# A change to a kernel

A Trainium2 kernel in raw Bass. Each change is traced through the code before it is run; then its result is given, and at the end why.

## The inputs

The reference program's inputs, by name, type and shape:

~~~text
x: float32 [8, 256, 128]
ctx_1024: float32 [8, 1601, 128]
g_xattn: float32 [1]
g_ffn: float32 [1]
L0_xattn_Wq: float32 [128, 128]
L0_xattn_bq: float32 [128]
L0_xattn_Wo: float32 [128, 128]
L0_xattn_bo: float32 [128]
L0_ffn_router_w: float32 [64, 128]
L0_ffn_e_bias: float32 [64]
L0_ffn_Wg: float32 [64, 128, 64]
L0_ffn_Wu: float32 [64, 128, 64]
L0_ffn_Wd: float32 [64, 64, 128]
L0_ffn_SWg: float32 [128, 128]
L0_ffn_SWu: float32 [128, 128]
L0_ffn_SWd: float32 [128, 128]
~~~

## The kernel

This version passes the check below. Parts that the changes do not touch are left out, as marked.

~~~python
from contextlib import ExitStack
import concourse.bass as bass
from concourse import mybir
F32 = mybir.dt.float32
F32R = mybir.dt.float32r
BF16 = mybir.dt.bfloat16
ALU = mybir.AluOpType
ACT = mybir.ActivationFunctionType
AX = mybir.AxisListType
P = 128
HEADS, E = 16, 8
QUAD = 4
# ... lines 13 to 17 left out
SLOTS = [(0, 0, 0), (8, 0, 1), (16, 0, 2), (24, 1, 0), (40, 1, 1), (48, 2, 0)]
# ... lines 19 to 21 left out
def build(nc, x, ctx, g_x, g_f, Wq, bq, Wo, bo, router_w, e_bias, Wg, Wu, Wd, SWg, SWu, SWd, out):
    B, L, D = x.shape
    S = ctx.shape[1]
    NE, _, I = Wg.shape
    T = B * L // P
    ST = -(-S // P)
    LAST = S - (ST - 1) * P
    CH = 4 * P
    SC = -(-S // CH)
    SPAD = ST * P
    NQ = B * HEADS // QUAD
    QPB = HEADS // QUAD
    SCALE = float(E) ** -0.5
    assert D == P and HEADS * E == P and L == 2 * P and QPB == SLOTS4 and ST % 2 == 1
    k_parts = nc.dram_tensor("k_parts", [3, B, P, SPAD], BF16).ap()
    q_parts = nc.dram_tensor("q_parts", [3, P, B * L], BF16).ap()
    with ExitStack() as top:
        def sb(name, shape, dt=F32, where=top):
            return where.enter_context(nc.sbuf_tensor(name, shape, dt))
        def sem(name):
            return top.enter_context(nc.semaphore(name))
        ps = top.enter_context(nc.psum_tensor("ps", [P, 8, CH], F32))
# ... lines 44 to 46 left out
        rwT = sb("rwT", [P, NE])
        bo_b = sb("bo_b", [P, P])
        eb_b = sb("eb_b", [P, NE])
        gates = sb("gates", [P, 2])
        tanh_g = sb("tanh_g", [P, 2])
# ... lines 52 to 54 left out
        o_sb = sb("o_sb", [P, NQ, L])
        UNITS = NE * I // P
        wg_sb = sb("wg_sb", [P, 2, UNITS + 1, P], F32R)
        sel = sb("sel", [P, UNITS, P], F32R)
        x_tiles = sb("x_tiles", [P, T, D])
        quad_loaded, ones_set = [sem(f"quad_loaded{i}") for i in range(SLOTS4)], sem("ones_set")
        x_loaded = sem("x_loaded")
        folded = lambda a: a.rearrange("(c two) (i g a) d -> c (two i) g a d", two=2, g=QUAD, a=P // E)
        v = dict(locals())
        with ExitStack() as held:
# ... lines 65 to 70 stand in the diff
def load_slot_rows(sp, v, b, i, slot):
    kst, qst, L, S, quad_loaded = v["kst"], v["qst"], v["L"], v["S"], v["quad_loaded"]
    base, kp, qp = SLOTS[slot]
    for j in range(2):
        r = 64 * j + base
        kd = v["k_parts"][kp, bass.ds(b, 1), :, 0:S].rearrange("a p s -> (a p) s")
        kd = kd.rearrange("(h e) s -> e h s", e=E)[:, QUAD * i + j:QUAD * i + j + 3:2, :]
        sp.dma_start(kst[r:r + E, i, :, 0:S], kd).then_inc(quad_loaded[i], 16)
        qd = v["q_parts"][qp, :, bass.ds(b * L, L)]
        qd = qd.rearrange("(h e) l -> e h l", e=E)[:, QUAD * i + j:QUAD * i + j + 3:2, :]
        sp.dma_start(qst[r:r + E, i, :, j * L:(j + 1) * L], qd).then_inc(quad_loaded[i], 16)
def project(nc, v):
    top, sem = v["top"], v["sem"]
    ps, ident, wqT, woT, rwT = v["ps"], v["ident"], v["wqT"], v["woT"], v["rwT"]
    stats, moments, rstd = v["stats"], v["moments"], v["rstd"]
    B, L, D, S, T, ST, LAST, CH, SC = (v[n] for n in ("B", "L", "D", "S", "T", "ST", "LAST", "CH", "SC"))
    k_parts, q_parts, NE = v["k_parts"], v["q_parts"], v["NE"]
    v_sb = v["v_sb"]
    with ExitStack() as local:
        def sb(name, shape, dt=F32):
            return local.enter_context(nc.sbuf_tensor(name, shape, dt))
# ... lines 92 to 95 left out
        xn = room[:, 0:T * D].rearrange("p (t d) -> p t d", d=D)
# ... lines 97 to 99 left out
        turned, full, rest = (room[:, at:at + 2 * CH].rearrange("p (s n) -> p s n", s=2)
                              for at in range(T * D + 16 * D, T * D + 16 * D + 6 * CH, 2 * CH))
        ones_row = room[0:SHIFT_ROWS, T * D + 16 * D + 6 * CH:T * D + 16 * D + 6 * CH + v["SPAD"] // 2].bitcast(BF16)
        x_sb = sb("x_sb", [P, T, D])
        NPART = 5
        parts = sb("parts", [P, NPART, 3, CH], BF16)
        loaded_w, loaded_bq, loaded_small, loaded_x = (
            sem("loaded_w"), sem("loaded_bq"), sem("loaded_small"), sem("loaded_x"))
        loaded_ctx = [sem(f"loaded_ctx{i}") for i in range(RING)]
        parts_out = [sem(f"parts_out{i}") for i in range(NPART)]
        operands_zero, ones_set = sem("operands_zero"), v["ones_set"]
        ident_made, ident_ready = sem("ident_made"), sem("ident_ready")
        w_turned, w_ready = sem("w_turned"), sem("w_ready")
        stat_done, mean_done, var_ready, std_ready, rstd_ready, xn_ready = (
            sem(n) for n in ("stat_done", "mean_done", "var_ready", "std_ready", "rstd_ready", "xn_ready"))
        chunk_turned, chunk_ready = sem("chunk_turned"), sem("chunk_ready")
        k_done, k_saved, v_done, v_saved = sem("k_done"), sem("k_saved"), sem("v_done"), sem("v_saved")
        part1, rest1, part2, part3 = sem("part1"), sem("rest1"), sem("part2"), sem("part3")
        tanh_done = v["tanh_done"] = sem("tanh_done")
        chunks = [("k", b, c) for b in range(B) for c in range(SC)]
        chunks[2 * SC:2 * SC] = [("q", 0, c) for c in range(B * L // CH)]
# ... lines 121 to 137 left out
        FIRST_LOAD = 2 * SC + B * L // CH + 1
        LOADS, OVER = 2 * len(SLOTS), len(chunks) - FIRST_LOAD - 3
        def parts_leave(sp, n):
            kind, b, c = chunks[n]
            w = width(kind, c)
            to = k_parts[:, b, :, c * CH:c * CH + w] if kind == "k" else q_parts[:, :, c * CH:c * CH + w]
            sp.wait_ge(part3, n + 1)
            sp.dma_start(to.rearrange("t p s -> p t s"), parts[:, n % NPART, :, 0:w]).then_inc(parts_out[n % NPART], 16)
        with nc.Block() as block:
            @block.sync
            def _(sp):
                def load_chunk(n):
# ... lines 150 to 155 left out
                    first = c * CH
# ... lines 157 to 160 left out
                    if whole < len(tiles(kind, c)):
                        sp.dma_start(raw(n)[0:LAST, whole, :], v["ctx"][b, first + whole * P:S, :])\
# ... lines 163 to 166 left out
                sp.dma_start(w_raw[0:NE, 2, :], v["router_w"]).then_inc(loaded_w, 16)
# ... lines 168 to 177 left out
                sp.dma_start(v["eb_b"][:, :], row(v["e_bias"]).to_broadcast((P, NE))).then_inc(loaded_small, 16)
                sp.dma_start(v["gates"][:, 0:1], row(v["g_x"]).to_broadcast((P, 1))).then_inc(loaded_small, 16)
                sp.dma_start(v["gates"][:, 1:2], row(v["g_f"]).to_broadcast((P, 1))).then_inc(loaded_small, 16)
                for n, (kind, b, c) in enumerate(chunks):
# ... lines 182 to 185 left out
                    if n == 4:
                        sp.wait_ge(operands_zero, 3)
                        for j in range(2):
# ... lines 189 to 191 left out
                            sp.dma_start(v["kst"][r:r + SHIFT_ROWS, :, :, :].rearrange("r i p s -> r (i p) s"), ones)\
# ... lines 193 to 197 left out
                    if FIRST_LOAD <= n < FIRST_LOAD + OVER:
                        for at in range(LOADS * (n - FIRST_LOAD) // OVER, LOADS * (n - FIRST_LOAD + 1) // OVER):
                            load_slot_rows(sp, v, 0, at // len(SLOTS), at % len(SLOTS))
# ... lines 201 to 204 left out
            def _(pool):
# ... lines 206 to 209 left out
                nc.gpsimd.memset(v["kst"][:, :, :, :].rearrange("p i a s -> p (i a s)").bitcast(F32), 0.0)\
                  .then_inc(operands_zero, 1)
                nc.gpsimd.memset(v["qst"][:, :, :, :].rearrange("p i a s -> p (i a s)").bitcast(F32), 0.0)\
# ... lines 213 to 220 left out
            def _(pe):
                pe.wait_ge(ident_ready, 1)
                pe.wait_ge(loaded_w, 3 * 16)
                for i, n in enumerate((P, P, NE)):
                    last = nc.tensor.transpose(ps[:, 7, i * P:i * P + n], w_raw[0:n, i, :], ident[0:n, 0:n])
                last.then_inc(w_turned, 1)
                pe.wait_ge(w_ready, 1)
                def turn(n):
# ... lines 229 to 235 left out
                    for i, r in tiles(kind, c):
                        src = raw(n)[0:r, i, :] if kind == "k" else xn[:, 4 * c + i, :]
                        last = nc.tensor.transpose(ps[:, n % 2, i * P:i * P + r], src, ident[0:r, 0:r])
                    last.then_inc(chunk_turned, 1)
                turn(0)
                values = 0
                for n, (kind, b, c) in enumerate(chunks):
# ... lines 243 to 246 left out
                        pe.wait_ge(k_saved, n - 1)
                    w = width(kind, c)
                    nc.tensor.matmul(ps[:, 2 + n % 2, 0:w], wqT[:, :], turned[:, n % 2, 0:w], start=True, stop=True)\
                      .then_inc(k_done, 1)
                    if kind == "k":
                        if values >= 1:
                            pe.wait_ge(v_saved, sum(1 for ch in chunks[:max(n - 1, 0)] if ch[0] == "k"))
                        for i, r in tiles(kind, c):
                            last = nc.tensor.matmul(ps[0:r, 4 + n % 2, i * P:(i + 1) * P],
# ... lines 256 to 261 stand in the diff
                for i, (dst, n) in enumerate(((wqT, P), (woT, P), (rwT, NE))):
                    last = nc.scalar.activation(dst[:, :], ps[:, 7, i * P:i * P + n], ACT.Copy)
                last.then_inc(w_ready, 1)
                def copy_turned(n):
                    w = width(chunks[n][0], chunks[n][2])
                    act.wait_ge(chunk_turned, n + 1)
                    if n >= 2:
                        act.wait_ge(k_done, n - 1)
                        vals = sum(1 for ch in chunks[:n - 1] if ch[0] == "k")
                        act.wait_ge(v_done, vals)
                    nc.scalar.activation(turned[:, n % 2, 0:w], ps[:, n % 2, 0:w], ACT.Copy).then_inc(chunk_ready, 1)
                def second(n):
                    w = width(chunks[n][0], chunks[n][2])
                    act.wait_ge(rest1, n + 1)
                    nc.scalar.activation(parts[:, n % NPART, 1, 0:w], rest[:, n % 2, 0:w], ACT.Copy).then_inc(part2, 1)
                copy_turned(0)
                copy_turned(1)
                for n, (kind, b, c) in enumerate(chunks):
# ... lines 280 to 283 left out
                    nc.scalar.activation(parts[:, n % NPART, 0, 0:w], full[:, s, 0:w], ACT.Copy).then_inc(part1, 1)
# ... lines 285 to 288 left out
                    if n == STATS_AT:
                        act.wait_ge(var_ready, 1)
                        nc.scalar.activation(rstd[:, :], rstd[:, :], ACT.Sqrt).then_inc(std_ready, 1)
                second(len(chunks) - 1)
                act.wait_ge(loaded_small, 4 * 16)
                nc.scalar.activation(v["tanh_g"][:, :], v["gates"][:, :], ACT.Tanh).then_inc(tanh_done, 1)
            @block.vector
            def _(dve):
# ... lines 297 to 305 left out
                for n, (kind, b, c) in enumerate(chunks):
# ... lines 307 to 316 left out
                    if n == STATS_AT + 2:
# ... lines 318 to 320 left out
                        for t in range(T):
                            nc.vector.tensor_scalar(xn[:, t, :], x_sb[:, t, :], moments[:, t, 0:1], rstd[:, t:t + 1],
# ... lines 323 to 330 left out
                    if kind == "k":
                        values += 1
                        dve.wait_ge(v_done, values)
                        whole = sum(1 for _, r in tiles(kind, c) if r == P)
                        if whole:
                            bias = bq_b[:, :].rearrange("p (a n) -> p a n", a=1).to_broadcast((P, whole, P))
                            last = nc.vector.tensor_tensor(
                                v_sb[:, b, 4 * c:4 * c + whole, :],
                                ps[:, 4 + s, 0:whole * P].rearrange("p (t n) -> p t n", n=P), bias, ALU.add)
                        if whole < len(tiles(kind, c)):
                            last = nc.vector.tensor_tensor(v_sb[0:LAST, b, ST - 1, :],
                                                           ps[0:LAST, 4 + s, whole * P:(whole + 1) * P],
# ... lines 343 to 348 stand in the diff
    k_parts, q_parts, SPAD = v["k_parts"], v["q_parts"], v["SPAD"]
    LT = L // P
    MAXES = QUAD * LT * SC
    BM, NM, BO = 4, 3, 7
    TURN_AT = 3
    PLACE_AT = TURN_AT + 2
    TURN_CHUNKS = MAXES * (TURN_AT + 1) // ST
    BT = BM + TURN_CHUNKS % NM
    assert (MAXES + 1) % NM == 0
    def bank(k):
        return BM + (k + (k >= TURN_CHUNKS)) % NM
    LOADS = 2 * 2 * len(SLOTS) * 16
    with ExitStack() as local:
        def sb(name, shape, dt=F32):
            return local.enter_context(nc.sbuf_tensor(name, shape, dt))
        kst, qst = v["kst"], v["qst"]
# ... lines 365 to 371 stand in the diff
        mpad = sb("mpad", [P, LT, 2, P])
        quad_loaded, wg_sb, UNITS = v["quad_loaded"], v["wg_sb"], v["UNITS"]
# ... lines 374 to 380 stand in the diff
        scores_ready, probs_ready, probs_free, out_free = (
            sem("scores_ready"), sem("probs_ready"), sem("probs_free"), sem("out_free"))
        def rows(t):
            return LAST if t == ST - 1 else P
        def chunk_list(t):
            return range(MAXES * t // ST, MAXES * (t + 1) // ST)
        with nc.Block() as block:
            @block.sync
            def _(sp):
                for i in range(2, SLOTS4):
                    for slot in range(len(SLOTS)):
                        load_slot_rows(sp, v, 0, i, slot)
                for c in range(v["T"] // QUAD):
                    for g in range(QUAD):
                        sp.dma_start(v["x_tiles"][:, QUAD * c + g, :], v["folded"](v["x"])[c, :, g, :, :])\
                          .then_inc(v["x_loaded"], 16)
                with sp.Fori(1, B) as b:
                    for i in range(SLOTS4):
                        sp.wait_ge(out_free, SLOTS4 * b + i - 1)
                        for slot in range(len(SLOTS)):
                            load_slot_rows(sp, v, b, i, slot)
            @block.gpsimd
            def _(pool):
# ... lines 404 to 409 left out
                def cut_weights(first, units, done):
                    hi, lo = (wg_sb[:, part, bass.ds(first, units), :].rearrange("h u c -> h (u c)")
                              for part in range(2))
# ... lines 413 to 420 left out
                with pool.Fori(0, B) as b:
                    for i in range(SLOTS4):
# ... lines 423 to 427 left out
                        src = v_sb[:, bass.ds(b, 1), :, QUAD * E * i:QUAD * E * (i + 1)]\
# ... lines 429 to 434 left out
                        for j in range(2):
                            r = 64 * j + SHIFT_ROW
                            nc.gpsimd.memset(qst[r:r + SHIFT_ROWS, (i + 2) % SLOTS4, :, :], 0.0)\
                              .then_inc(shift_cleared, 1)
                        pool.wait_ge(shift_cleared, 2 * q + 2)
                        if i == 2:
                            cut_weights(4 * b, 4, b + 1)
                pool.wait_ge(bo_scaled, 1)
                pool.wait_ge(v["x_loaded"], 16 * v["T"])
                bias = v["bo_b"][:, :].rearrange("p (a d) -> p a d", a=1).to_broadcast((P, v["T"], P))
                nc.gpsimd.tensor_tensor(v["x_tiles"][:, :, :], v["x_tiles"][:, :, :], bias, ALU.add)\
                  .then_inc(x_biased, 1)
# ... lines 447 to 455 stand in the diff
                        pe.wait_ge(shift_placed, 2 * (SLOTS4 * b + i - 1) + 2)
# ... lines 457 to 465 stand in the diff
                        pe.wait_ge(max_free, MAXES * (q + 1) + TURN_CHUNKS - NM + 1)
                    for p in range(2):
                        for lt in range(LT):
                            last = nc.tensor.transpose(ps[:, BT, p * L + lt * P:p * L + (lt + 1) * P],
                                                       mpad[:, lt, p, :], ident[:, :])
                    last.then_inc(negmax_turned, 1)
                def score(b, i, t, between):
                    n = ST * (SLOTS4 * b + i) + t
                    s = (i + t) % 2
# ... lines 475 to 479 left out
                    for p in range(2):
                        last = nc.tensor.matmul(ps[0:m, 2 * s + p, :], kst[:, i, p, t * P:t * P + m],
                                                qst[:, i, p, :], start=True, stop=True)
                        if p == 0:
                            between()
                    last.then_inc(scores_ready, 1)
                def weigh(b, i, t, between):
# ... lines 487 to 493 left out
                    for g in range(QUAD):
                        p, j = g // 2, g % 2
                        last = nc.tensor.matmul(ps[32 * g:32 * g + E + 1, BO, 0:L],
                                                vq[0:m, i % 2, t, g, :],
                                                probs[0:m, (i * ST + t) % PROBS, p, j * L:(j + 1) * L],
                                                start=(t == 0), stop=(t == ST - 1))
                        if g < QUAD - 1:
                            between(g)
                    last.then_inc(probs_free, 1)
                def batch(b, last_batch):
                    for i in range(SLOTS4):
                        for t in range(ST):
                            bm, im = (b, i + 2) if i + 2 < SLOTS4 else (b + 1, i + 2 - SLOTS4)
                            maxima = not (last_batch and i + 2 >= SLOTS4)
                            if maxima and t == 0:
                                pe.wait_ge(quad_loaded[im], LOADS * (bm + 1))
# ... lines 510 to 516 left out
                            if i2 < SLOTS4:
                                score(b, i2, t2, lambda: None)
                            elif not last_batch:
                                score(b + 1, 0, t2, lambda: None)
                            next_chunk()
                            weigh(b, i, t, lambda g: next_chunk() if g in (0, 2) else None)
                            for k in ks:
                                max_chunk(bm, im, k)
                            if t == TURN_AT and not (last_batch and i + 1 >= SLOTS4):
                                turn_maxima(SLOTS4 * b + i + 1, not (last_batch and i + 2 >= SLOTS4))
# ... lines 527 to 533 stand in the diff
                score(0, 0, 0, lambda: None)
                score(0, 0, 1, lambda: None)
                with pe.Fori(0, B - 1) as b:
                    batch(b, False)
                batch(B - 1, True)
            @block.scalar
            def _(act):
                def place(q, i):
                    act.wait_ge(negmax_turned, q + 1)
                    for j in range(2):
                        r = 64 * j + SHIFT_ROW
                        nc.scalar.activation(qst[r:r + SHIFT_ROWS, i, :, j * L:(j + 1) * L],
                                             ps[r:r + SHIFT_ROWS, BT, :].rearrange("r (p l) -> r p l", p=2), ACT.Copy)\
# ... lines 547 to 558 left out
                place(0, 0)
                with act.Fori(0, B - 1) as b:
                    batch(b, False)
                batch(B - 1, True)
            @block.vector
            def _(dve):
                nc.vector.memset(mpad[:, :, :, :], 0.0).then_inc(max_split, 1)
                nc.vector.memset(ps[:, BO, :], 0.0).then_inc(out_free, 2)
                dve.wait_ge(v["tanh_done"], 1)
                nc.vector.tensor_scalar(v["bo_b"][:, :], v["bo_b"][:, :], v["tanh_g"][:, 0:1], None, ALU.mult)\
# ... lines 569 to 579 stand in the diff
                    if step == 0:
                        dve.wait_ge(max_free, MAXES * (q + 1))
                        nc.vector.tensor_reduce(negm[:, :], mx[:, i % 2, :, :], AX.X, ALU.max, negate=True)\
                           .then_inc(max_taken, 1)
                    elif step == 1:
                        dve.wait_ge(max_taken, q + 1)
                        nc.vector.tensor_copy(negm1[:, :], negm[:, :]).then_inc(max_first, 1)
                    elif step == 2:
                        dve.wait_ge(max_first, q + 1)
                        if not (isinstance(q, int) and q < 1):
# ... lines 590 to 595 left out
                def save(q):
                    dve.wait_ge(probs_free, PROBS + ST * (q + 1))
                    dst = o_sb[:, q:q + 1, :] if isinstance(q, int) else o_sb[:, bass.ds(q, 1), :]
                    nc.vector.tensor_copy(dst.rearrange("p a l -> p (a l)"), ps[:, BO, 0:L])\
                       .then_inc(out_free, 1)
                def batch(b, last_batch):
                    for i in range(SLOTS4):
                        q = SLOTS4 * b + i
                        maxima = not (last_batch and i + 2 >= SLOTS4)
                        bm, im = (b, i + 2) if i + 2 < SLOTS4 else (b + 1, i + 2 - SLOTS4)
                        for k in range(MAXES):
                            if maxima:
                                take(bm, im, k)
# ... lines 609 to 615 stand in the diff
                    negate(0, 0, k)
                with dve.Fori(0, B - 1) as b:
                    batch(b, False)
                batch(B - 1, True)
def mix_and_experts(nc, v):
    sem, ps, ident, o_sb = v["sem"], v["ps"], v["ident"], v["o_sb"]
    B, L, D, T, CH, NE, I = (v[n] for n in ("B", "L", "D", "T", "CH", "NE", "I"))
    stats, moments, rstd, tanh_g = v["stats"], v["moments"], v["rstd"], v["tanh_g"]
    woT, rwT, eb_b, wgu_gate, sel = v["woT"], v["rwT"], v["eb_b"], v["wg_sb"], v["sel"]
    UNITS = v["UNITS"]
    ALLU = UNITS + 1
    NC = B * L // CH
    TPC = CH // P
    GROUP = NE // GROUPS
    STAGES = 4
    H3 = 3
    assert TPC == QUAD and ALLU % 2 == 1 and ALLU % H3 == 0 and 2 * NE == P and GROUP == 8 and T * NE == 2 * CH
    with ExitStack() as local:
        def sb(name, shape, dt=F32, where=local):
            return where.enter_context(nc.sbuf_tensor(name, shape, dt))
        xr = sb("xr", [P, 2, B * L], F32R)
        wu_sb = sb("wu_sb", [P, 2, ALLU, P], F32R)
        wd_sb = sb("wd_sb", [P, 2, ALLU, D], F32R)
        coefT = sb("coefT", [P, B * L], F32R)
# ... lines 640 to 647 left out
        xn = scratch.rearrange("p (t d) -> p t d", d=D)
        xnT = from_room(T * D)
        scores, sfc, coef = (from_room(T * NE).rearrange("p (t e) -> p t e", e=NE) for _ in range(3))
        gbest = from_room(T * 8).rearrange("p (t k) -> p t k", k=8)
        gtake = from_room(T * 8).rearrange("p (t k) -> p t k", k=8)
        gscore, gleft, gmask = (from_room(T * GROUPS).rearrange("p (t g) -> p t g", g=GROUPS) for _ in range(3))
        wsum = from_room(T)
        with ExitStack() as early:
            den = sb("den", [P, 2, 2 * HEADS], where=early)
            attn = sb("attn", [P, 2, QUAD, P], where=early)
            attnT = sb("attnT", [P, 2, CH], where=early)
# ... lines 659 to 664 stand in the diff
                sem(n) for n in ("mixed", "stat2", "mean2", "var2", "std2", "rstd2", "xn2_ready"))
            xn_turned, xnT_ready, logits_ready, scores_done, xr_hi, xr_ready = (
                sem(n) for n in ("xn_turned", "xnT_ready", "logits_ready", "scores_done", "xr_hi", "xr_ready"))
            w_arrived, w_high, w_parts = (
                [sem(f"w_arrived{i}") for i in range(STAGES)], sem("w_high"), sem("w_parts"))
            route, ident_folded, sel_ready, coef_done, coef_hi, coef_ready, coef_turned, coefT_ready = (
                sem(n) for n in ("route", "ident_folded", "sel_ready", "coef_done", "coef_hi", "coef_ready",
                                 "coef_turned", "coefT_ready"))
            queries = o_sb[:, :, :].rearrange("p q (a m) -> p q a m", m=P // E)
            cuts = []
            for n in range(UNITS // 4):
                cuts.append((v["Wu"][8 * n:8 * n + 8, :, :].rearrange("e h i -> h e i"), wu_sb, 4 * n, 4))
            cuts.append((v["SWu"], wu_sb, UNITS, 1))
            for n in range(UNITS // 4):
                cuts.append((v["Wd"][8 * n:8 * n + 8, :, :].rearrange("(u a) i h -> (a i) u h", a=2), wd_sb, 4 * n, 4))
            cuts.append((v["SWd"], wd_sb, UNITS, 1))
            def part_of(cut, part):
                _, w, first, units = cut
                return w[:, part, first:first + units, :].rearrange("h u c -> h (u c)")
            with nc.Block() as block:
                @block.sync
                def _(sp):
                    for n, (src, w, _, units) in enumerate(cuts):
                        if n >= STAGES:
                            sp.wait_ge(w_parts, n - STAGES + 1)
                        dst = stage[:, n % STAGES, 0:units * P]
                        if units > 1:
                            dst = dst.rearrange("h (e i) -> h e i", i=src.shape[2])
                        sp.dma_start(dst, src).then_inc(w_arrived[n % STAGES], 16)
                @block.gpsimd
                def _(pool):
# ... lines 696 to 704 stand in the diff
                        pool.wait_ge(w_high, n + 1)
                        nc.gpsimd.tensor_tensor(part_of(cut, 1), stage[:, n % STAGES, 0:cut[3] * P],
                                                part_of(cut, 0).bitcast(F32), ALU.subtract).then_inc(w_parts, 1)
                @block.tensor
                def _(pe):
                    def turn_pair(r):
                        if r >= 2:
                            pe.wait_ge(attn_ready, r - 1)
                        for t in (2 * r, 2 * r + 1):
                            for n in range(4):
                                last = nc.tensor.transpose(
                                    ps[:, t % 4, n * P:(n + 1) * P],
                                    queries[:, 8 * (t // 4):8 * (t // 4) + 8, :, t % 4 * 4 + n], ident[:, :])
                        last.then_inc(turned_o, 1)
                    def turn_attn(c):
# ... lines 720 to 722 left out
                        for i in range(TPC):
                            last = nc.tensor.transpose(ps[:, 4 + c % 2, i * P:(i + 1) * P], attn[:, c % 2, i, :],
                                                       ident[:, :])
                        last.then_inc(attn_turned, 1)
                    def project_out(c):
                        pe.wait_ge(attnT_ready, c + 1)
                        if c >= 2:
                            pe.wait_ge(mixed, c - 1)
                        for i in range(TPC):
                            last = nc.tensor.matmul(ps[:, 6 + c % 2, i * P:(i + 1) * P],
                                                    attnT[:, c % 2, i * P:(i + 1) * P], woT[:, :],
                                                    start=True, stop=True)
# ... lines 735 to 751 stand in the diff
                        turn_pair(2 * c)
                        turn_pair(2 * c + 1)
                        if c >= 2:
                            project_out(c - 2)
                        if c >= 1:
                            turn_attn(c - 1)
                    project_out(NC - 2)
                    turn_attn(NC - 1)
                    project_out(NC - 1)
                    for c in range(NC):
# ... lines 762 to 764 left out
                    router(NC - 1)
                    for c in range(NC):
                        pe.wait_ge(coef_ready, c + 1)
                        if c >= 2:
                            pe.wait_ge(coefT_ready, c - 1)
                        for i in range(TPC):
                            last = nc.tensor.transpose(
                                ps[:, c % 2, i * P:(i + 1) * P],
                                cr[:, TPC * c + i, :, :].rearrange("p a e -> p (a e)").bitcast(F32), ident[:, :])
                        last.then_inc(coef_turned, 1)
                @block.scalar
                def _(act):
                    def cut_high(n):
# ... lines 778 to 811 stand in the diff
                        act.wait_ge(coef_done, 1)
                        nc.scalar.activation(cr[:, tiles, 0, :], coef[:, tiles, :], ACT.Copy).then_inc(coef_hi, 1)
                    for c in range(NC):
                        act.wait_ge(coef_turned, c + 1)
                        nc.scalar.activation(coefT[:, c * CH:(c + 1) * CH], ps[:, c % 2, :], ACT.Copy)\
                          .then_inc(coefT_ready, 1)
                @block.vector
                def _(dve):
                    def normalise(r):
# ... lines 821 to 829 left out
                        nc.vector.tensor_tensor(at, o[:, :, 0:E].rearrange("p (m g) e -> p m g e", g=QUAD),
                                                d3.rearrange("p (m g) e -> p m g e", g=QUAD), ALU.mult)\
                           .then_inc(attn_ready, 1)
                    def mix(c):
                        tiles = x_sb[:, TPC * c:TPC * (c + 1), :].rearrange("p t d -> p (t d)")
                        dve.wait_ge(projected, c + 1)
                        nc.vector.scalar_tensor_tensor(tiles, ps[:, 6 + c % 2, :], tanh_g[:, 0:1], tiles,
                                                       ALU.mult, ALU.add).then_inc(mixed, 1)
                        dve.wait_ge(mixed, c + 1)
                        for t in range(TPC * c, TPC * (c + 1)):
                            nc.vector.bn_stats(stats[:, t, :], x_sb[:, t, :]).then_inc(stat2, 1)
                        for t in range(TPC * c, TPC * (c + 1)):
                            dve.wait_ge(stat2, t + 1)
                            nc.vector.bn_aggr(moments[:, t, :], stats[:, t, :]).then_inc(mean2, 1)
                        dve.wait_ge(mean2, TPC * (c + 1))
                        nc.vector.tensor_scalar(rstd[:, TPC * c:TPC * (c + 1)], moments[:, TPC * c:TPC * (c + 1), 1],
                                                EPS, None, ALU.add).then_inc(var2, 1)
                    def scale(c):
                        dve.wait_ge(std2, c + 1)
                        part = rstd[:, TPC * c:TPC * (c + 1)]
                        nc.vector.reciprocal(part, part).then_inc(rstd2, 1)
                        dve.wait_ge(rstd2, c + 1)
                        for t in range(TPC * c, TPC * (c + 1)):
                            last = nc.vector.tensor_scalar(xn[:, t, :], x_sb[:, t, :], moments[:, t, 0:1],
                                                           rstd[:, t:t + 1], ALU.subtract, ALU.mult)
                        last.then_inc(xn2_ready, 1)
                    dve.wait_ge(v["x_biased"], 1)
                    for r in range(6):
                        normalise(r)
                    mix(0)
                    normalise(6)
                    normalise(7)
                    mix(1)
                    scale(0)
                    mix(2)
                    scale(1)
# ... lines 866 to 871 stand in the diff
                        ins.then_inc(route, 1)
                    def settle():
                        dve.wait_ge(route, steps[0])
                    link(nc.vector.memset(gtake[:, :, :], FILLER))
                    half = T // 2
                    for n in range(2):
                        dve.wait_ge(scores_done, n + 1)
                        tiles = slice(half * n, half * (n + 1))
                        ebias = eb_b[:, :].rearrange("p (a e) -> p a e", a=1).to_broadcast((P, half, NE))
# ... lines 881 to 894 left out
                    while width > 1:
                        width //= 2
                        new_high, beaten, best_low, new_low = (piece(width) for _ in range(4))
                        a, b = slice(0, width), slice(width, 2 * width)
# ... lines 899 to 927 left out
                    left = scratch[:, 0:T * NE].rearrange("p (t e) -> p t e", e=NE)
# ... lines 929 to 934 left out
                    link(nc.vector.tensor_reduce(wsum[:, :], sfc[:, :, :], AX.X, ALU.add))
# ... lines 936 to 940 left out
                    wsums = wsum[:, :].rearrange("p (t a) -> p t a", a=1).to_broadcast((P, T, NE))
                    nc.vector.scalar_tensor_tensor(coef[:, :, :], sfc[:, :, :], ROUTE_SCALE, wsums,
                                                   ALU.mult, ALU.mult).then_inc(coef_done, 1)
                    for c in range(NC):
                        tiles = slice(TPC * c, TPC * (c + 1))
# ... lines 946 to 949 left out
        gact, h = (from_room(H3 * CH).rearrange("p (s c) -> p s c", c=CH) for _ in range(2))
        gu = from_room(2 * CH).rearrange("p (s c) -> p s c", c=CH)
        y_sb, res = from_room(CH), from_room(CH)
        hr = sb("hr", [P, 2, H3, CH], F32R)
        CREDIT = H3
        g_done, act_done, u_done, gu_done, h_done, h_high, h_cut = (
            sem(n) for n in ("g_done", "act_done", "u_done", "gu_done", "h_done", "h_high", "h_cut"))
        down_done, y_saved, y_turned, res_ready, out_sent = (
            sem(n) for n in ("down_done", "y_saved", "y_turned", "res_ready", "out_sent"))
        BG, BU, BC, BY, BYT = 0, 2, 4, 6, 7
# ... lines 960 to 963 left out
        with nc.Block() as block:
            @block.tensor
            def _(pe):
                PASSES = ((0, 1), (1, 0), (0, 0))
                def gate_up(c, k):
                    u, tok = ALLU * c + k, bass.ds(c * CH, CH)
                    pe.wait_ge(h_done, CREDIT + (u - 1 if k >= 2 else u - 2))
                    for bank, w, done in ((gate_bank(k), wgu_gate, g_done), (up_bank(k), wu_sb, u_done)):
                        for n, (i, j) in enumerate(PASSES):
                            last = nc.tensor.matmul(ps[:, bank, :], w[:, i, k, :], xr[:, j, tok],
                                                    start=(n == 0), stop=(n == 2))
                        if done is u_done and k < UNITS:
                            if k == 0:
                                pe.wait_ge(h_done, CREDIT + u)
                            last = nc.tensor.matmul(ps[:, BC + k % 2, :], sel[:, k, :], coefT[:, tok],
                                                    start=True, stop=True)
                        last.then_inc(done, 1)
                def down(c, k):
# ... lines 982 to 984 left out
                    for n, (i, j) in enumerate(PASSES):
                        last = nc.tensor.matmul(ps[:, BY, :], wd_sb[:, i, k, :], hr[:, j, k % H3, :],
                                                start=(k == 0 and n == 0), stop=(k == ALLU - 1 and n == 2))
                    last.then_inc(down_done, 1)
                def chunk(c, last_chunk):
# ... lines 990 to 996 left out
                    for i in range(TPC):
                        last = nc.tensor.transpose(ps[:, BYT, i * P:(i + 1) * P], y_sb[:, i * P:(i + 1) * P],
                                                   ident[:, :])
                    last.then_inc(y_turned, 1)
# ... lines 1001 to 1003 left out
                with pe.Fori(0, NC - 1) as c:
                    chunk(c, False)
                chunk(NC - 1, True)
            @block.scalar
            def _(act):
                def gate(c, k):
# ... lines 1010 to 1012 left out
                    nc.scalar.activation(gact[:, k % H3, :], ps[:, gate_bank(k), :], ACT.Silu).then_inc(act_done, 1)
                def cut_high(c, k):
                    u = ALLU * c + k
                    act.wait_ge(h_done, CREDIT + u + 1)
                    act.wait_ge(down_done, CREDIT + u - 2)
                    nc.scalar.activation(hr[:, 0, k % H3, :], h[:, k % H3, :], ACT.Copy).then_inc(h_high, 1)
                def chunk(c, last_chunk):
                    for k in range(ALLU):
# ... lines 1021 to 1024 left out
                        cut_high(c, k)
                    act.wait_ge(down_done, CREDIT + ALLU * (c + 1))
                    nc.scalar.activation(y_sb[:, :], ps[:, BY, :], ACT.Copy).then_inc(y_saved, 1)
                act.sem_inc(y_saved, 1)
                gate(0, 0)
                with act.Fori(0, NC - 1) as c:
                    chunk(c, False)
                chunk(NC - 1, True)
            @block.gpsimd
            def _(pool):
                pool.sem_inc(h_cut, CREDIT)
                with pool.Fori(0, NC) as c:
# ... lines 1037 to 1041 left out
            def _(dve):
# ... lines 1043 to 1057 left out
                def result(c):
                    dve.wait_ge(y_turned, c + 1)
                    dve.wait_ge(out_sent, 16 * QUAD * (c + 1))
                    tiles = x_sb[:, TPC * c:TPC * (c + 1), :] if isinstance(c, int) else x_sb[:, bass.ds(TPC * c, TPC), :]
                    nc.vector.scalar_tensor_tensor(res, ps[:, BYT, :], tanh_g[:, 1:2],
# ... lines 1063 to 1067 left out
                with dve.Fori(0, NC - 1) as c:
# ... lines 1069 to 1073 left out
                for k in range(2, ALLU):
                    hidden(NC - 1, k)
                result(NC - 1)
            @block.sync
            def _(sp):
                sp.sem_inc(out_sent, 16 * QUAD)
                flat = v["out"].rearrange("b l d -> (b l) d")
                with sp.Fori(0, NC) as c:
                    sp.wait_ge(res_ready, c + 1)
                    for g in range(QUAD):
                        rows = flat[bass.ds(c * CH, CH), :].rearrange("(i g a) d -> i g a d", g=QUAD, a=P // E)
                        sp.dma_start(rows[:, g, :, :], res[:, g * D:(g + 1) * D]).then_inc(out_sent, 16)
                sp.wait_ge(out_sent, 16 * QUAD * (NC + 1))
# ... lines 1087 to 1104 left out
~~~

## The check

Each version is built for the chip and then run in the instruction-level simulator with its race detector on. The run must end, and the outputs must be finite and agree with the reference within bounds. A version can fail by a data race, a semaphore race, a deadlock, NaN or inf, wrong values, a read of memory that it has not written, or a refusal by the build. The simulator fills memory that was never written with NaN and refuses most reads of bytes that still belong to an earlier tile. The race detector takes semaphore waits and drains, with what follows from them, as order. Queue order serves between TensorE's matmuls and transposes, except in the row-tile case below; on another engine it does not order a compute instruction's write after an earlier compute instruction's read, whatever the distance. It also counts as data races, when nothing orders them, two engines on one PSUM bank and 32-partition quadrant, reads included; two matmuls from different row tiles of one tiling mode into one bank and quadrant; and two Pool instructions in which different Q7 cores both read or both write the same 16 partitions, the cores being counted from each operand's start partition. A wait on an engine's compute instruction covers its earlier compute instructions. Most reads of SBUF or PSUM bytes last written under another tensor's name are refused, padding included.

## Change 1, to the kernel above

~~~diff
--- before.py
+++ after.py
@@ -65,6 +65,9 @@
             v["v_sb"] = sb("v_sb", [P, B, ST, P], where=held)
             v["kst"] = sb("kst", [P, SLOTS4, 2, SPAD], BF16, where=held)
             v["qst"] = sb("qst", [P, SLOTS4, 2, 2 * L], BF16, where=held)
+            v["mx"] = sb("mx", [P, 2, L // P * QUAD, SC], where=held)
+            v["max_scored"], v["max_free"] = sem("max_scored"), sem("max_free")
+            v["EARLY"] = 12
             project(nc, v)
             attend(nc, v)
         mix_and_experts(nc, v)
@@ -256,6 +259,11 @@
                                                     turned[:, n % 2, i * P:i * P + r], wqT[:, :], start=True, stop=True)
                         last.then_inc(v_done, 1)
                         values += 1
+                pe.wait_ge(v["quad_loaded"][0], 16 * 4 * len(SLOTS))
+                for k in range(v["EARLY"]):
+                    if k >= 2:
+                        pe.wait_ge(v["max_free"], k - 1)
+                    max_scores(nc, v, 0, k, 6 + k % 2).then_inc(v["max_scored"], 1)
             @block.scalar
             def _(act):
                 act.wait_ge(w_turned, 1)
@@ -343,6 +351,20 @@
                                                            bq_b[0:LAST, :], ALU.add)
                         last.then_inc(v_saved, 1)
                 first_rest(len(chunks) - 1)
+                for k in range(v["EARLY"]):
+                    dve.wait_ge(v["max_scored"], k + 1)
+                    take_maxima(nc, v, 0, k, 6 + k % 2).then_inc(v["max_free"], 1)
+def max_scores(nc, v, i, k, bank):
+    SC, CH, L, S = v["SC"], v["CH"], v["L"], v["S"]
+    c, g, lt = k % SC, (k // SC) % QUAD, k // (SC * QUAD)
+    p, j = g // 2, g % 2
+    w = min(CH, S - c * CH)
+    return nc.tensor.matmul(v["ps"][:, bank, 0:w], v["qst"][:, i, p, j * L + lt * P:j * L + (lt + 1) * P],
+                            v["kst"][:, i, p, c * CH:c * CH + w], start=True, stop=True)
+def take_maxima(nc, v, i, k, bank):
+    SC, CH, S = v["SC"], v["CH"], v["S"]
+    w = min(CH, S - (k % SC) * CH)
+    return nc.vector.reduce_max(v["mx"][:, i % 2, k // SC, k % SC:k % SC + 1], v["ps"][:, bank, 0:w], AX.X)
 def attend(nc, v):
     sem, ps, ident, o_sb, v_sb = v["sem"], v["ps"], v["ident"], v["o_sb"], v["v_sb"]
     B, L, S, ST, LAST, CH, SC, NQ, SCALE = (v[n] for n in ("B", "L", "S", "ST", "LAST", "CH", "SC", "NQ", "SCALE"))
@@ -365,7 +387,7 @@
         stage = sb("stage", [P, CH])
         probs = sb("probs", [P, PROBS, 2, 2 * L])
         vq = sb("vq", [P, 2, ST, QUAD, E + 1])
-        mx = sb("mx", [P, 2, LT * QUAD, SC])
+        mx = v["mx"]
         negm = sb("negm", [P, LT * QUAD])
         negm1 = sb("negm1", [P, LT * QUAD], BF16)
         MP = 64 + SHIFT_ROW + SHIFT_ROWS
@@ -374,7 +396,7 @@
         bo_scaled = sem("bo_scaled")
         x_biased = v["x_biased"] = sem("x_biased")
         ones_in_v, w_loaded, w_cut_hi, w_cut = sem("ones_in_v"), sem("w_loaded"), sem("w_cut_hi"), sem("w_cut")
-        max_scored, max_free = sem("max_scored"), sem("max_free")
+        max_scored, max_free = v["max_scored"], v["max_free"]
         max_taken, max_split, max_first = sem("max_taken"), sem("max_split"), sem("max_first")
         negmax_ready, negmax_turned, shift_placed = sem("negmax_ready"), sem("negmax_turned"), sem("shift_placed")
         shift_cleared, v_placed, v_settled = sem("shift_cleared"), sem("v_placed"), sem("v_settled")
@@ -447,9 +469,6 @@
             @block.tensor
             def _(pe):
                 def max_chunk(b, i, k):
-                    c, g, lt = k % SC, (k // SC) % QUAD, k // (SC * QUAD)
-                    p, j = g // 2, g % 2
-                    w = min(CH, S - c * CH)
                     done = MAXES * (SLOTS4 * b + i) + k
                     place = k + (k >= TURN_CHUNKS) - NM
                     if place == TURN_CHUNKS and not (isinstance(b, int) and b == 0 and i == 0):
@@ -457,9 +476,7 @@
                     elif not (place < 0 and isinstance(b, int) and b == 0 and i == 0):
                         taken = place - (place > TURN_CHUNKS) if place >= 0 else place
                         pe.wait_ge(max_free, done - k + taken + 1)
-                    nc.tensor.matmul(ps[:, bank(k), 0:w],
-                                     qst[:, i, p, j * L + lt * P:j * L + (lt + 1) * P],
-                                     kst[:, i, p, c * CH:c * CH + w], start=True, stop=True).then_inc(max_scored, 1)
+                    max_scores(nc, v, i, k, bank(k)).then_inc(max_scored, 1)
                 def turn_maxima(q, next_follows=True):
                     pe.wait_ge(negmax_ready, q + 1)
                     if next_follows:
@@ -527,7 +544,7 @@
                 pe.sem_inc(probs_free, PROBS)
                 for i in range(2):
                     pe.wait_ge(quad_loaded[i], LOADS)
-                    for k in range(MAXES):
+                    for k in range(v["EARLY"] if i == 0 else 0, MAXES):
                         if i == 1 and k == TURN_CHUNKS:
                             turn_maxima(0)
                         max_chunk(0, i, k)
@@ -569,11 +586,9 @@
                    .then_inc(bo_scaled, 1)
                 maxpad = mpad[:, :, :, :].rearrange("m l p (j c) -> m (l p) j c", j=2)
                 def take(b, i, k):
-                    w = min(CH, S - (k % SC) * CH)
                     done = MAXES * (SLOTS4 * b + i) + k
                     dve.wait_ge(max_scored, done + 1)
-                    nc.vector.reduce_max(mx[:, i % 2, k // SC, k % SC:k % SC + 1], ps[:, bank(k), 0:w], AX.X)\
-                       .then_inc(max_free, 1)
+                    take_maxima(nc, v, i, k, bank(k)).then_inc(max_free, 1)
                 def negate(q, i, step):
                     one = negm1[:, :].rearrange("m (a j) -> m a j", j=2)
                     both = negm[:, :].rearrange("m (a j) -> m a j", j=2)
@@ -609,7 +624,7 @@
                             if not (last_batch and i + 1 >= SLOTS4):
                                 negate(q + 1, i + 1, k)
                         save(q)
-                for k in range(MAXES):
+                for k in range(v["EARLY"], MAXES):
                     take(0, 0, k)
                 for k in range(MAXES):
                     take(0, 1, k)
@@ -659,6 +674,7 @@
             stage = sb("stage2", [P, STAGES, CH], where=early)
             cr = sb("cr", [P, T, 2, NE], F32R, where=early)
             ident2 = sb("ident2", [P, NE], where=early)
+            warm = sb("warm", [P, 1], where=early)
             turned_o, den_done, attn_ready, attn_turned, attnT_ready, projected = (
                 sem(n) for n in ("turned_o", "den_done", "attn_ready", "attn_turned", "attnT_ready", "projected"))
             mixed, stat2, mean2, var2, std2, rstd2, xn2_ready = (
@@ -696,9 +712,10 @@
                     nc.gpsimd.tensor_tensor(ident2[:, :], ident[:, 0:NE], ident[:, NE:2 * NE], ALU.add)\
                       .then_inc(ident_folded, 1)
                     for n, cut in enumerate(cuts):
-                        if n == len(cuts) // 2:
+                        if n == 2 * len(cuts) // 3:
                             for c in range(NC):
                                 part = slice(c * CH, (c + 1) * CH)
+                                pool.wait_ge(xnT_ready, c + 1)
                                 pool.wait_ge(xr_hi, c + 1)
                                 nc.gpsimd.tensor_tensor(xr[:, 1, part], xnT[:, part], xr[:, 0, part].bitcast(F32),
                                                         ALU.subtract).then_inc(xr_ready, 1)
@@ -735,17 +752,15 @@
                         last.then_inc(projected, 1)
                     def turn_xn(c):
                         pe.wait_ge(xn2_ready, c + 1)
-                        if c >= 2:
-                            pe.wait_ge(xr_hi, c - 1)
                         for i in range(TPC):
-                            last = nc.tensor.transpose(ps[:, c % 2, i * P:(i + 1) * P], xn[:, TPC * c + i, :],
+                            last = nc.tensor.transpose(ps[:, c, i * P:(i + 1) * P], xn[:, TPC * c + i, :],
                                                        ident[:, :])
                         last.then_inc(xn_turned, 1)
                     def router(c):
                         pe.wait_ge(xnT_ready, c + 1)
                         k = CH // NE
                         for t in range(TPC * c, TPC * (c + 1)):
-                            last = nc.tensor.matmul(ps[:, 2 + t // k, (t % k) * NE:(t % k + 1) * NE],
+                            last = nc.tensor.matmul(ps[:, 4 + t // k, (t % k) * NE:(t % k + 1) * NE],
                                                     xnT[:, t * P:(t + 1) * P], rwT[:, :], start=True, stop=True)
                         last.then_inc(logits_ready, 1)
                     for c in range(NC):
@@ -778,34 +793,51 @@
                         act.wait_ge(w_arrived[n % STAGES], 16 * (n // STAGES + 1))
                         nc.scalar.activation(part_of(cuts[n], 0), stage[:, n % STAGES, 0:cuts[n][3] * P], ACT.Copy)\
                           .then_inc(w_high, 1)
-                    for c in range(NC):
+                    def turned_attn(c):
                         act.wait_ge(attn_turned, c + 1)
                         if c >= 2:
                             act.wait_ge(projected, c - 1)
                         nc.scalar.activation(attnT[:, c % 2, :], ps[:, 4 + c % 2, :], ACT.Copy).then_inc(attnT_ready, 1)
-                        cut_high(2 * c)
-                        cut_high(2 * c + 1)
-                    for c in range(NC):
+                    def root(c):
                         act.wait_ge(var2, c + 1)
                         tiles = slice(TPC * c, TPC * (c + 1))
                         nc.scalar.activation(rstd[:, tiles], rstd[:, tiles], ACT.Sqrt).then_inc(std2, 1)
-                    for c in range(NC):
+                    def turned_xn(c):
                         act.wait_ge(xn_turned, c + 1)
-                        part = slice(c * CH, (c + 1) * CH)
-                        nc.scalar.activation(xnT[:, part], ps[:, c % 2, :], ACT.Copy).then_inc(xnT_ready, 1)
-                        nc.scalar.activation(xr[:, 0, part], ps[:, c % 2, :], ACT.Copy).then_inc(xr_hi, 1)
-                        cut_high(2 * NC + c)
+                        nc.scalar.activation(xnT[:, c * CH:(c + 1) * CH], ps[:, c, :], ACT.Copy).then_inc(xnT_ready, 1)
+                    def fetch_table(function):
+                        nc.scalar.activation(warm[:, :], tanh_g[:, 0:1], function)
+                    fetch_table(ACT.Sqrt)
+                    turned_attn(0)
+                    cut_high(0)
+                    cut_high(1)
+                    turned_attn(1)
+                    cut_high(2)
+                    cut_high(3)
+                    turned_attn(2)
+                    cut_high(4)
+                    turned_attn(3)
+                    root(0)
+                    root(1)
+                    cut_high(5)
+                    root(2)
+                    turned_xn(0)
+                    root(3)
+                    fetch_table(ACT.Sigmoid)
+                    for c in range(1, NC):
+                        turned_xn(c)
                     k = CH // NE
                     for c in range(T // k):
                         act.wait_ge(logits_ready, (c + 1) * k // TPC)
                         nc.scalar.activation(scores[:, k * c:k * (c + 1), :],
-                                             ps[:, 2 + c, :].rearrange("p (t e) -> p t e", e=NE), ACT.Sigmoid)\
+                                             ps[:, 4 + c, :].rearrange("p (t e) -> p t e", e=NE), ACT.Sigmoid)\
                           .then_inc(scores_done, 1)
+                    fetch_table(ACT.Silu)
                     act.wait_ge(ident_folded, 1)
                     nc.scalar.activation(sel[:, :, :].rearrange("p u (a i) -> p (u a) i", a=2),
                                          ident2[:, :].rearrange("p (e a) -> p e a", a=1).to_broadcast((P, NE, I)),
                                          ACT.Copy).then_inc(sel_ready, 1)
-                    for n in range(3 * NC, len(cuts)):
+                    for n in range(6, len(cuts)):
                         cut_high(n)
                     for c in range(NC):
                         tiles = slice(TPC * c, TPC * (c + 1))
@@ -866,6 +898,9 @@
                     mix(3)
                     scale(2)
                     scale(3)
+                    for c in range(NC):
+                        dve.wait_ge(xn_turned, c + 1)
+                        nc.vector.tensor_copy(xr[:, 0, c * CH:(c + 1) * CH], ps[:, c, :]).then_inc(xr_hi, 1)
                     steps = [0]
                     def link(ins):
                         steps[0] += 1
~~~

### Trace

1. Hunks in order.
- `held`: `mx`, `max_scored`, `max_free` move up; `EARLY` = 12.
- `project` PE: waits `quad_loaded[0]`, 12 matmuls into banks `6 + k % 2`.
- `project` DVE: 12 `take_maxima` from those banks into `mx`; two new helper functions.
- `attend`: `mx` and the two semaphores come from `v`.
- `max_chunk` and `take` call the helpers; the quad 0 loops start at k = 12 on PE and DVE.
- `early`: new `warm` [P, 1].
- Pool: the `xr[:, 1]` subtraction moves to cut `2 * len(cuts) // 3` and gains a wait on `xnT_ready`.
- `turn_xn`: bank `c % 2` becomes `c`; the `xr_hi` wait is removed.
- `router`: banks 2, 3 become 4, 5.
- ACT: reordered; `xr[:, 0]` copy removed; three `fetch_table` writes into `warm`; sigmoid reads banks 4, 5; tail cuts start at 6.
- DVE: new `tensor_copy` from `ps[:, c, :]` into `xr[:, 0]`, incrementing `xr_hi`.

2. Shapes. `2 * NE == P` gives NE = 64; `T * NE == 2 * CH` gives T = 16; so B·L = 2048, B = 8, NC = 4, `k = CH // NE` = 8. `Wu[8n:8n+8]` for 4 units each and `UNITS = NE * I // P` give I = 64, UNITS = 32, `len(cuts)` = 18. SC is not printed as a number; MAXES = 8·SC.

3. Is the early wait the right count? Each `load_slot_rows` issues 2 × 2 DMAs of 16, six slots give 384. The new wait is `16 * 4 * 6` = 384, equal to `attend`'s `LOADS = 2 * 2 * 6 * 16`. In `project`, `at` runs 0..11, `at // 6` gives quads 0 and 1, so quad 0 reaches exactly 384 and the next increments come only in `attend`. The full count means every load landed. The zeroing of `kst`/`qst` reaches SP through `operands_zero` ≥ 3 at n = 4, before those loads. The wait covering the DMA of ones into the `kst` shift rows is in left-out lines.

4. Banks 6 and 7 in `project`. Bank 7 held the weight transposes, read by ACT before `w_ready`, on which PE waited. Bank 6 has no printed user. k = 0, 1 write banks 6, 7 freely. k = 2 waits `max_free` ≥ 1 (read of k = 0, bank 6); k = 11 waits ≥ 10 (read of k = 9, bank 7). DVE waits `max_scored` ≥ k + 1. Each reduce writes its own `mx` column. Both semaphores stand at 12 at the block's end, and the ping-pong holds.

5. Continuation in `attend`. `take(0, 0, 12)` waits `max_scored` ≥ 13, given by `max_chunk(0, 0, 12)`. Its wait is at most `taken + 1` ≤ 11, already met. k = 12, 13, 14 fill the three banks 4..6 first used here. k = 15 waits for at least the read of k = 12 (`place` = 12 → 13, or `place` = 13 above `TURN_CHUNKS` → 13). The earlier project use of those banks is separated only by the block boundary, whose lowering is not printed. `mx` keeps one name across both phases, so the reduce in `negate` reads columns 0..11 as written under that name. Its size is unchanged and small.

6. `turn_xn` without `xr_hi`. Each c now has its own bank 0..3. The earlier users are `turn_pair` writes and `normalise` reads. DVE runs `normalise(7)` before `scale(0)`, and PE waits `xn2_ready` ≥ c + 1, which covers DVE's earlier instructions. That reuse is ordered.

7. Router banks 4, 5. The earlier readers are `turned_attn(0..3)` on ACT. `router(c)` waits `xnT_ready` ≥ c + 1, raised by `turned_xn(c)`, which follows `turned_attn(3)` on ACT, so the wait covers it. `router(0)`, `router(1)` fill bank 4; the sigmoid for c = 0 waits `logits_ready` ≥ 2; c = 1 waits ≥ 4 for bank 5. `router(2)`, `router(3)` write bank 5 only, so ACT's bank 4 read meets no write.

8. Do two engines now read banks 0..3 together? ACT: `turned_xn(c)` waits `xn_turned` ≥ c + 1, then reads `ps[:, c, :]`. DVE: `dve.wait_ge(xn_turned, c + 1)`, then `tensor_copy(..., ps[:, c, :])`. Both cover all four quadrants. The Trainium skill, "PSUM — Partial Sum Buffer", states that a ScalarE read with a VectorE read of one bank and quadrant collides, and the check counts reads too.
- c = 0: DVE's loop follows `scale(3)`, which waits `std2` ≥ 4, raised by `root(3)`. ACT issues `turned_xn(0)` before `root(3)`, so the wait covers it. Bank 0 is ordered.
- c = 1: ACT issues `turned_xn(1)` after `root(3)` and `fetch_table(ACT.Sigmoid)`. DVE's last wait on ACT is `std2` ≥ 4, which precedes it. `xn_turned` ≥ 2 comes from `turn_xn(1)` on PE, and PE's only printed link to ACT here is `router`'s `xnT_ready` wait. For `turn_xn(1)` to follow `turned_xn(1)` is impossible, since the latter waits on the former. ACT, for its part, has no wait on `xr_hi`. Both reads of bank 1 hang on the same increment and nothing orders them.
- c = 3: both wait `xn_turned` ≥ 4; again neither can precede that increment, and neither waits on the other. c = 2 is alike.
The missing order is structural, independent of timing. The new Pool wait on both `xnT_ready` and `xr_hi` orders Pool only.

9. `warm`. Three ACT writes to the same 4 bytes per partition, none with an increment or a wait between them. Between the first and second, ACT waits `attn_turned`, `var2` and `xn_turned`. `var2` ≥ 1 follows `mix(0)`, `projected`, `project_out(0)` and `attnT_ready` ≥ 1, whose instruction comes after the first fetch, so that pair is ordered. The third fetch follows `logits_ready` ≥ 4, which follows `router(3)` and `xnT_ready` ≥ 4, issued after the second fetch. Both pairs close. The input `tanh_g` was written by ACT in `project`. A negative value under `Sqrt` could fail the check; the gate signs are not printed.

10. Cycles in the new ACT order. `cut_high(4)` and `cut_high(5)` need `w_parts` ≥ 1 and ≥ 2, which Pool gives after `w_high` ≥ 1 and ≥ 2. Pool now stops at cut 12 for `xnT_ready` and `xr_hi`; ACT raises all `xnT_ready` before `cut_high(6)`, and DVE's `xr_hi` copies wait `xn_turned` from PE behind `scale(3)`, which needs `root(3)`, also before `cut_high(6)`. `root(0)` follows `turned_attn(3)`, which needs `projected` ≥ 2; `root(3)` needs `mix(3)`, which follows `scale(1)`, fed by `root(1)`. `turned_xn(0)` needs `project_out(3)` and `scale(0)`, both reachable. No cycle appears. Cuts 0..5 and 6..17 cover all 18.

11. The coefficient transposes into banks `c % 2` wait `coef_ready`, raised downstream of DVE's `coef_done` and `scores_done`, which follow both readers of banks 0 and 1.

12. The new DVE copy writes a float32r SBUF output from one PSUM input. The Trainium skill does not say whether VectorE may write float32r or how it rounds; Pool takes the remainder from the stored value with `xr[:, 0, part].bitcast(F32)`.

13. Weighing. The certain fault is step 8: ACT and DVE read banks 1, 2 and 3 with no order, first at bank 1, on every schedule. A fault from a negative value under `Sqrt` (step 9) would come earlier but depends on data; a refusal of the float32r output (step 12) has no printed support. The forecast is a PSUM bank conflict reported as a data race.

Verdict before the run: it fails with a data race (chance of passing: 4 in 100).

### Result

The version failed with a data race.

~~~text
PsumBankConflict: PSUM bank conflict (core 0): DVE READ(ps) and the earlier Activation READ(ps) both use PSUM bank 1, partitions 0-31, and nothing orders them: the earlier instruction is Activation instruction #611 and engine DVE is only synchronized with Activation instructions through #609.
Prior Instruction I-5586 : ACT Activation wait:S[xn_turned]>=2 out=[dt.float32@o_sb_set+2560:[[8192, 128], [1, 512]]] in=[dt.float32@ps_set+512:[[4096, 128], [1, 512]], 0, 1, 0] func=ActivationFunctionType.Copy  update:S[xnT_ready]++1
Current Instruction I-5774 : DVE TensorCopy wait:S[xn_turned]>=2 out=[dt.float32r@xr_set+512:[[4096, 128], [1, 512]]] in=[dt.float32@ps_set+512:[[4096, 128], [1, 512]]]  update:S[xr_hi]++1
~~~

## Trying a fix

Step 8 found this. Activation #611 is `turned_xn(1)`, the DVE TensorCopy its bank 1 partner; #609 is `root(3)`, seen through `std2`. The copy must wait for ACT's read, which `xnT_ready` signals; an ACT wait on `xr_hi` would delay `router`. No other printed bank read needs mending.

~~~diff
--- before.py
+++ after.py
@@ -900,5 +900,5 @@
                     scale(3)
                     for c in range(NC):
-                        dve.wait_ge(xn_turned, c + 1)
+                        dve.wait_ge(xnT_ready, c + 1)
                         nc.vector.tensor_copy(xr[:, 0, c * CH:(c + 1) * CH], ps[:, c, :]).then_inc(xr_hi, 1)
                     steps = [0]
~~~

`xnT_ready` ≥ c + 1 comes after ACT's read of bank c, and that read already waited on PE's transposes, so one wait orders the copy after both. No cycle arises: ACT raises all four counts without needing `xr_hi`, after `scale(3)` at the latest. Counts and space stay as they were. The remaining risk lies after the stop: the third `warm` write, the float32r rounding, the moved Pool subtraction and left-out lines. The printed orders hold, so passing is likely. Chance of passing: 89 in 100.

The patched version passed the check.

The run confirms that one changed wait clears the stop and that nothing else in the version fails; the patched version was not run on a chip. It is a cure: each DVE copy of bank `c` follows ACT's read. It gives up only the overlap of the two reads of one bank; `xr[:, 0]` stays on DVE. Pool's `pool.wait_ge(xnT_ready, c + 1)` is now implied by its `xr_hi` wait.

## Why change 1 failed

The deciding rule: two engines may not use one bank and quadrant unordered, reads included. The check states it, and the Trainium skill, "PSUM — Partial Sum Buffer", agrees: a ScalarE read overlapping a VectorE read raises `PSUM_COLLISION` and returns wrong data, so on a chip the copied values could be wrong whenever the two copies overlap. In the kernel before the change ScalarE made both copies, so one engine did both reads.

The trace in hindsight. Step 8 decided it. Step 9 opens with a false remark, that the three writes to `warm` have no wait between them: ScalarE waits on `attn_turned`, `var2`, `xn_turned` and `logits_ready` between them, as the step itself goes on to use, and its conclusion that both pairs are ordered holds.

The patched version still has the unread `Sqrt` write into `warm` (step 9) and the float32r output on VectorE from a PSUM input (step 12), so neither fails this check; that settles nothing about the chip. It also keeps the early maxima, so the orders that steps 3 to 5 rely on hold in the simulator.

Step 5 is false where it says that only the block boundary separates banks 4 to 6 from their use in `project`. The printed DVE reads of banks 4 and 5 there come before its first `max_free` increment, on which PE already waits in `project` at k = 2. Bank 6 is not written in `attend` before k = 13, and from there the `max_free` wait is at least 11, which covers the last early read of bank 6, that of k = 10.

Step 3 rested on an unprinted wait, the one on the DMA of ones. Step 11's wait in front of `coef_ready` lies in left-out lines.

To carry over. When one of two evacuations of a PSUM bank moves to another engine, check for each bank index that, where the two reads share a 32-partition quadrant, waits order one after the other, directly or through other instructions, as `std2` did for bank 0; a shared wait on the TensorE producer alone leaves the two reads free to collide.
